# A change to a kernel

A Trainium2 kernel in raw Bass. Each change is traced through the code before it is run; then its result is given, and at the end why.

## The inputs

From the reference program:

~~~python
kernel_name = 'mk_seq_preln_d1_jaxref_r8_29f8b2'
~~~

The reference program's inputs, by name, type and shape:

~~~text
L0_attn_x: float32 [32, 256, 128]
L0_attn_in_proj_w: float32 [512, 128]
L0_attn_conv_w: float32 [256, 256, 4]
L0_attn_conv_b: float32 [256]
L0_attn_dt_w: float32 [256, 256]
L0_attn_dt_b: float32 [256]
L0_attn_A_log: float32 [256, 16]
L0_attn_D: float32 [256]
L0_attn_B_w: float32 [16, 256]
L0_attn_C_w: float32 [16, 256]
L0_attn_out_w: float32 [128, 256]
L0_ffn_sg_w: float32 [256, 128]
L0_ffn_su_w: float32 [256, 128]
L0_ffn_sd_w: float32 [128, 256]
L0_ffn_router_w: float32 [8, 128]
L0_ffn_routing_bias: float32 [8]
L0_ffn_wg: float32 [8, 256, 128]
L0_ffn_wu: float32 [8, 256, 128]
L0_ffn_wd: float32 [8, 128, 256]
~~~

## The kernel

This version passes the check below. Parts that the changes do not touch are left out, as marked.

~~~python
from contextlib import ExitStack
import numpy as np
import concourse.bass as bass
from concourse import mybir
F32 = mybir.dt.float32
BF16 = mybir.dt.bfloat16
I32 = mybir.dt.int32
U32 = mybir.dt.uint32
ALU = mybir.AluOpType
ACT = mybir.ActivationFunctionType
AX = mybir.AxisListType
P = 128
DM = 128
CH = 256
HALVES = CH // P
NS = 16
TAPS = 4
SEQ = 256
TOKENS = 32 * SEQ
TOK = 512
SPG = TOK // SEQ
CHUNKS = TOK // P
PAIRS = CHUNKS // 2
GROUPS = TOKENS // TOK
UNITS = GROUPS * NS
EXPERTS = 8
HID = 256
LN_EPS = 1e-5
STATE_EPS = 1e-6
CLIP = 5.0
DT_MIN = 1e-4
ALONE = 2
BATCHES = tuple((g, g + 1) for g in range(0, GROUPS - ALONE, 2)) + tuple((g,) for g in range(GROUPS - ALONE, GROUPS))
MOST = max(len(gs) for gs in BATCHES) * CHUNKS
ROUTED = tuple(2 * len(gs) * TOK // P + EXPERTS - 1 for gs in BATCHES)
SHARED = tuple(len(gs) * CHUNKS for gs in BATCHES)
MOST_ROUTED = max(ROUTED)
SLOTS = MOST_ROUTED * P
WROW = 3 * HID
KINDS = "pppsspspppppppss"
COMB_DVE = 4
DA_RING = 5
H_RING = 3
DB_BANKS = 3
C_RING = 6
C_LEAD = 3
DBT_RING = 3
DB_LEAD = 2
CLAMP_LEAD = 1
EXP_LEAD = 4
W_RING = 8
X1_RING = 6
ROUTE_RING = 5
ROUTE_OPS = 29
ROUTE_STEPS = 26
PE_SLOTS = (
# ... lines 57 to 60 left out
DVE_SLOTS = (
# ... lines 62 to 66 left out
ACT_SLOTS = (
# ... lines 68 to 70 left out
POOL_SLOTS = (
    "d C c C c", "ln1 S c d d", "S gate0 gate1 c c", "d d C S S", "c d ln2 C C", "C C c d c", "d S c S d",
    "C d S c S", "clip0 S c C S", "C d d C d", "c c S C S", "S clip1 d C c", "w0 w1 c C S", "c C S S d", "C d")
SP_SLOTS = (
    "c W T c W T", "W W W O W O", "c c c Y c T", "T O c O W Y", "Y W Y c T T", "W Y T c T O", "Y c O T c c",
    "W O Y Y O Y", "T Y W T W Y", "xl T W cs c c", "O O O c T Y", "T W T O Y W", "O W Y Y c O", "O Y O T")
PE_FIRST = (
# ... lines 78 to 81 left out
DVE_FIRST = (
# ... lines 83 to 85 left out
ACT_FIRST = (
# ... lines 87 to 89 left out
POOL_FIRST = (
    "c d S c S", "S c S d c", "d c S d S", "S c c d S", "d c S c d", "S c d d c", "clip0 c d d d", "S S w0 clip1 c",
    "c d w1 d c", "d S S d S", "c S")
SP_FIRST = (
    "c c c W W cs W", "T Y W c O Y Y", "Y T W T Y O O", "Y T O W xl c c", "O T O O T c W", "W O O W O W Y",
    "W W T Y c O Y", "T T T W c T c", "c Y Y Y c Y W", "T c T c O c O", "W O c W T T Y", "O Y T Y O")
PE_LAST = (
    "X h U X N", "U G yb0 X yb1", "N G op G xn2T", "X U X G N", "U logit N G U", "X N G U rank", "N U N X G",
    "U X N G G", "X N G U U", "X N X G U", "U N X G U", "X X N N G", "X N U G N", "X U N G U", "G")
DVE_LAST = (
    "yd0 C C yd1 C s0", "Q C P x1 C P", "C stats2 C Q P lg", "r P r Q r r", "r r r C r r", "r C s1 r r r",
    "Q r r Q r r", "r P Q Q P r", "P Q r r r r", "r Q r r P r", "r r C P Q P", "Q C P P P C", "Q C P Q C P",
    "C Q Q P C Q")
ACT_LAST = (
    "X e0 Y e1 V", "xn2T E V X X", "E X V X E", "Y V sig V E", "E E Y X V", "E Y V Y Y", "X Y E X E", "V Y Y E E",
    "V V X Y X", "E V X V Y", "X E X Y X", "Y E Y V V", "V X E Y X", "E V Y")
POOL_LAST = (
    "S S gate0", "gate1 C C", "S C C", "C S ln2", "S S S", "C S S", "C C S", "S S C", "C C C", "C S C", "S S C",
    "C S")
SP_LAST = (
    "T W T", "W O T", "T O W", "T O W", "O W O", "O W T", "W T T", "W O T", "T O W", "O O O", "T W W", "W T W",
    "O W W", "O T T", "T O O", "O W T")
MISC_STAGE = {"xnT": 1, "u0": 1, "u1": 1, "dt0": 1, "dt1": 1, "bc": 1, "z0": 1, "z1": 1,
              "cT": 1, "wT0": 1, "wT1": 1, "yb0": -1, "yb1": -1, "op": -1, "xn2T": -1, "logit": -1, "rank": -1}
MISC_REST = {"v0": "u0", "v1": "u1", "f0": "dt0", "f1": "dt1"}
STEPS = range(-1, GROUPS + 4)
SHARED_AT = 9
SCATTER_AT = 14
LAST_SCATTER = 4
ROUTED_LAG = 4
TAIL_LAG = 4
QUAD_SLOTS = 4
TAIL = NS * GROUPS + 1
TAIL_QUAD = 1
ACT_STORES = NS * GROUPS
TAIL_FETCH = 4
END_SLOTS = 14
END_FROM = NS * GROUPS - END_SLOTS
END_QUAD = 2
GATE_LAGS = (0, 1)
SILU_LAG = 1
UP_LAGS = (2, 2)
PROD_LAGS = (2, 3)
DOWN_LAGS = (3, 3)
EVAC_LAG = 3
TAIL_LAGS = (0, 0, 1, 1, 2, 2)
WEIGHT_LEAD = 2
XT_LEAD = 2
LOAD_LEAD = 5
GATHER_LAG = 4
def scatter_from(b):
    last = BATCHES[b][-1]
    return NS * (last + 1) + (LAST_SCATTER if last == GROUPS - 1 else SCATTER_AT)
def chunks_per_slot(b):
    return 1 if b < len(BATCHES) - 3 else 2
# ... lines 145 to 160 left out
ORDER = quad_order()
QUAD = {quad: at for at, (_, quad) in enumerate(ORDER)}
def bank_sets():
    sets, before, last = [], [], {}
    for at, (slot, _) in enumerate(ORDER):
        chosen = 0 if slot < TAIL else (sets[-1] + 1) % 3
        sets.append(chosen)
        before.append(last.get(chosen))
        last[chosen] = at
    return sets, before
BANK_SET, BEFORE = bank_sets()
def tiles_of_quad(quad):
    return 4 if quad[0] == "shared" else min(4, ROUTED[quad[1]] - 4 * quad[2])
def plan():
    due = {}
    def put(kind, slot, *args):
        due.setdefault((kind, slot), []).append(args)
# ... lines 178 to 214 left out
def group_of(k, offset):
    g = k + offset
    return g if 0 <= g < GROUPS else None
def batch_of(g):
    for b, gs in enumerate(BATCHES):
        if g == gs[-1]:
            return b
    return None
def place_of(g):
    for b, gs in enumerate(BATCHES):
        if g in gs:
            return b, g - gs[0]
def in_turn(tables, k):
    seen = {}
    for line in tables[0 if k < 0 else 1 if k < GROUPS else 2]:
        for name in line.split():
            yield name, NS * k + seen.get(name, 0)
            seen[name] = seen.get(name, 0) + 1
# ... lines 233 to 245 left out
def at_least(eng, sem, value):
    if value > 0:
        eng.wait_ge(sem, value)
ROUTED0 = tuple(sum(ROUTED[:b]) for b in range(len(BATCHES)))
XT0 = tuple(sum(-(-r // 4) for r in ROUTED[:b]) for b in range(len(BATCHES)))
TAIL_TILE = ROUTED0[-2]
def places_in(ring, wide):
    return ring * wide // WROW
SPARE = (places_in(DA_RING, HALVES * TOK) + places_in(DBT_RING, CHUNKS * CH) + places_in(2, HALVES * TOK)
         + places_in(C_RING, TOK))
def quad_of_routed(at):
    b = max(b for b in range(len(BATCHES)) if ROUTED0[b] <= at)
    return QUAD["routed", b, (at - ROUTED0[b]) // 4]
def routed_quad(at):
    b = max(b for b in range(len(BATCHES)) if XT0[b] <= at)
    return b, at - XT0[b]
def of_kind(kind, j):
    full, n = divmod(j, NS)
    return full * KINDS.count(kind) + KINDS[:n].count(kind)
def build(nc, x, w_in, w_z, w_conv, w_dt, w_bc, w_out, chan, w_router, b_router,
# ... lines 266 to 272 left out
    with ctx:
        def sb(name, shape, dtype=F32):
            return ctx.enter_context(nc.sbuf_tensor(name, shape, dtype))
        def pb(name, shape):
            return ctx.enter_context(nc.psum_tensor(name, shape, F32))
        def sem(name):
            return ctx.enter_context(nc.semaphore(name))
        ident = sb("ident", [P, P])
        square = sb("square", [P, P])
        tri = sb("tri", [P, P], BF16)
        ones_bf = sb("ones_bf", [P, P], BF16)
        rank = sb("rank", [P, EXPERTS])
        steps_of = sb("steps_of", [P, MOST])
        tile_no = sb("tile_no", [1, MOST_ROUTED])
        ones8 = sb("ones8", [P, EXPERTS])
        eps = sb("eps", [P, 1])
        neg_half = sb("neg_half", [P, CHUNKS])
        wtap = sb("wtap", [P, TAPS, CH])
        wz_sb = sb("wz_sb", [P, CH])
        wdt_sb = sb("wdt_sb", [P, HALVES, CH])
        wbc_sb = sb("wbc_sb", [P, HALVES, 2 * NS])
        wout_sb = sb("wout_sb", [P, HALVES, DM])
        wr_sb = sb("wr_sb", [P, EXPERTS])
        br_sb = sb("br_sb", [P, CHUNKS * EXPERTS])
        ws_sb = sb("ws_sb", [P, WROW])
        chan_sb = sb("chan_sb", [P, HALVES, NS + 3])
        A_sb = sb("A_sb", [P, HALVES, NS])
        amin = sb("amin", [P, 1])
        amin_all = sb("amin_all", [1, 1])
        flag = sb("flag", [1, 1], I32)
        x_sb = sb("x_sb", [P, 4, CHUNKS, DM])
        stats = sb("stats", [P, CHUNKS, 6])
        mv1 = sb("mv1", [P, CHUNKS, 2])
        rs1 = sb("rs1", [P, CHUNKS])
        nm1 = sb("nm1", [P, CHUNKS])
        xn = sb("xn", [P, CHUNKS, DM])
        xnT = sb("xnT", [P, SPG, TAPS - 1 + SEQ])
        u_sb = sb("u_sb", [P, 3, HALVES, TOK])
        dt_sb = sb("dt_sb", [P, 2, HALVES, TOK])
        w_sb = sb("w_sb", [P, HALVES, TOK])
        wT = sb("wT", [P, 2, CHUNKS, CH])
        bcT = sb("bcT", [P, 2, 2, CHUNKS, NS])
        c_rows = sb("c_rows", [CHUNKS * NS, P])
        sz = sb("sz", [P, 2, HALVES, TOK])
        dA = sb("dA", [P, DA_RING, HALVES, TOK])
        dBT = sb("dBT", [P, DBT_RING, CHUNKS, CH])
        h = sb("h", [P, H_RING, HALVES, TOK])
        c_wide = sb("c_wide", [P, C_RING, TOK])
        yT = sb("yT", [P, CHUNKS, CH])
        yz = sb("yz", [P, HALVES, TOK])
        x1 = sb("x1", [P, X1_RING, CHUNKS, DM])
        mv2 = sb("mv2", [P, CHUNKS, 2])
        rs2 = sb("rs2", [P, CHUNKS])
        nm2 = sb("nm2", [P, CHUNKS])
        xn2 = sb("xn2", [P, 4, CHUNKS, DM])
        xn2T = sb("xn2T", [P, 4, TOK])
        stage = dA[:].rearrange("p n h t -> p (n h t)")
        wconv_sb = stage[:, 0:HALVES * TAPS * CH].rearrange("p (h k c) -> p h k c", h=HALVES, k=TAPS)
        win_sb = stage[:, HALVES * TAPS * CH:HALVES * TAPS * CH + HALVES * DM].rearrange("p (h d) -> p h d", h=HALVES)
        logit = sb("logit", [P, MOST, EXPERTS])
        prob = sb("prob", [P, MOST, EXPERTS])
        hit = [sb(f"hit{j}", [P, MOST, EXPERTS]) for j in range(2)]
        key = sb("key", [P, MOST, EXPERTS])
        rest = sb("rest", [P, MOST, EXPERTS])
        both_hits = sb("both_hits", [P, MOST, EXPERTS], BF16)
        top = [sb(f"top{j}", [P, MOST]) for j in range(2)]
        win = sb("win", [P, MOST])
        share = sb("share", [P, MOST])
        weight = sb("weight", [P, ROUTE_RING, 2, MOST])
        full = sb("full", [P, EXPERTS, MOST])
        tiles_of = sb("tiles_of", [P, EXPERTS])
        ends = sb("ends", [P, EXPERTS])
        begins = sb("begins", [P, EXPERTS])
        place = sb("place", [P, MOST, EXPERTS])
        slot_f = sb("slot_f", [P, 2, MOST])
        slot = sb("slot", [P, ROUTE_RING, 2, MOST], U32)
        passed_ends = sb("passed_ends", [1, MOST_ROUTED, EXPERTS])
        expert_f = sb("expert_f", [1, MOST_ROUTED])
        expert_of = sb("expert_of", [1, ROUTE_RING, MOST_ROUTED], I32)
        xt = sb("xt", [P, 2, 4, DM])
        xT = sb("xT", [P, 2, 4, P])
# ... lines 354 to 362 left out
        def misc_bank(name, g):
            if misc_at[name, g] in at_start and misc_at[name, g] % 2:
                return p_gu[1][:].rearrange("p f t -> p (f t)")
            return p_misc[:]
        def misc_before(name, g):
            at = misc_at[name, g]
            return at - 2 if at in at_start else at - 1
# ... lines 370 to 374 left out
        def weights_of(at):
            if at < TAIL_TILE:
                return wring[:, at % W_RING], w_loaded[at % W_RING], 16 * (at // W_RING + 1)
            turn, place = divmod(at - TAIL_TILE, SPARE + W_RING)
            if place < SPARE:
                return spare[place], spare_loaded[place], 16 * (turn + 1)
            place = (TAIL_TILE + place - SPARE) % W_RING
            return wring[:, place], w_loaded[place], 16 * (len(range(place, TAIL_TILE, W_RING)) + turn + 1)
        def down_bank(at):
            into = p_gu[0][:].rearrange("p f t -> p (f t)") if ORDER[at][0] < TAIL else p_db[2][:]
            return into.rearrange("p (c d) -> p c d", c=4)
        def input_bank(j, half):
            return p_db[(HALVES * j + half) % DB_BANKS]
# ... lines 388 to 392 left out
        mixer_weights = sem("mixer_weights")
        consts = sem("consts")
        pool_passed = sem("pool_passed")
        ident_set = sem("ident_set")
# ... lines 397 to 410 left out
        ln1_stats = sem("ln1_stats")
        ln1_mv = sem("ln1_mv")
        ln1_step = sem("ln1_step")
        xn_ready = sem("xn_ready")
        misc_in_psum = sem("misc_in_psum")
        misc_emptied = sem("misc_emptied")
# ... lines 417 to 443 left out
        up_in_psum = sem("up_in_psum")
        silu_done = sem("silu_done")
        prod_done = sem("prod_done")
        down_in_psum = sem("down_in_psum")
        dn_emptied = sem("dn_emptied")
        ys_stored = [sem(f"ys_stored{j}") for j in range(2)]
        ysel_loaded = sem("ysel_loaded")
        comb_done = sem("comb_done")
        last_comb = sem("last_comb")
        last_loaded = [sem(f"last_loaded{c}") for c in range(CHUNKS)]
        comb_scaled = sem("comb_scaled")
        out_stored = [sem(f"out_stored{j}") for j in range(X1_RING)]
        mixer_loads = [(wz_sb[:], w_z), (wdt_sb[:], w_dt), (wbc_sb[:], w_bc),
                       (wout_sb[:], w_out), (wr_sb[:], w_router),
                       (br_sb[:], b_router.broadcast_to([P, CHUNKS * EXPERTS])), (ws_sb[:], w_shared)]
        CONSTS = 5 + EXPERTS + MOST + MOST_ROUTED
        TAP_USES = TAPS // 2
        block = ctx.enter_context(nc.Block())
        @block.sync
        def _(sp):
            sp.dma_start(x_sb[:, 0], x_v[0]).then_inc(x_loaded[0], 16)
            sp.dma_start(win_sb, w_in).then_inc(in_loaded, 16)
            sp.dma_start(chan_sb[:], chan).then_inc(chan_loaded, 16)
            for k in range(TAPS):
                sp.dma_start(wconv_sb[:, :, k], w_conv[:, :, k]).then_inc(tap_loaded[k], 16)
            for tile, src in mixer_loads:
                sp.dma_start(tile, src).then_inc(mixer_weights, 16)
            sp.dma_start(x_sb[:, 1], x_v[1]).then_inc(x_loaded[1], 16)
            sp.wait_ge(zeros_set, 1)
            zeros = ysel[:].rearrange("p j c d -> p (j c) d")
            for j in range(2):
                for first in range(0, MOST_ROUTED, 2 * CHUNKS):
                    rows = min(2 * CHUNKS, MOST_ROUTED - first)
                    sp.dma_start(xs[j][first * P:(first + rows) * P].rearrange("(r p) d -> p r d", p=P),
                                 zeros[:, 0:rows]).then_inc(xs_zeroed, 16)
            def load_x(k):
                g = group_of(k, 2)
                if g is None or g < 2:
                    return
                if g >= 4:
                    sp.wait_ge(misc_emptied, misc_at["op", g - 4])
                sp.dma_start(x_sb[:, g % 4], x_v[g]).then_inc(x_loaded[g % 4], 16)
            def store_rows(g):
                sp.wait_ge(misc_emptied, misc_at["cT", g])
                at_least(sp, times_c, HALVES * NS * (g - 1))
                sp.dma_start(row_sets[g % 2].rearrange("n (c t) -> c n t", c=CHUNKS), c_rows[:]).then_inc(rows_stored, 16)
            def load_c(j):
                if not 0 <= j < UNITS:
                    return
                g, n = divmod(j, NS)
                if n == 0:
                    sp.wait_ge(rows_stored, 16 * (g + 1))
                at_least(sp, times_c, HALVES * (j - C_RING + 1))
                sp.dma_start(c_wide[:, j % C_RING], row_sets[g % 2][n:n + 1].broadcast_to([P, TOK])
                             ).then_inc(c_loaded[j % C_RING], 16)
# ... lines 499 to 513 left out
            def load_tiles(b, q):
                at = XT0[b] + q
                n = min(4, ROUTED[b] - 4 * q)
                if q == 0:
                    sp.wait_ge(xs_stored[b % 2], 32 * sum(SHARED[c] for c in range(b % 2, b + 1, 2)))
                if at >= 2:
                    sp.wait_ge(misc_in_psum, misc_at[("xt",) + routed_quad(at - 2)])
                sp.dma_start(xt[:, at % 2, 0:n], xs[b % 2][4 * q * P:(4 * q + n) * P].rearrange(
                    "(j p) d -> p j d", p=P)).then_inc(xt_loaded[at % 2], 16)
            def store_tiles(b, q):
                at = XT0[b] + q
                n = min(4, ROUTED[b] - 4 * q)
                if q == 0 and b >= 2:
                    sp.wait_ge(ysel_loaded, 128 * sum(len(gs) for gs in BATCHES[:b - 1]))
                sp.wait_ge(dn_emptied, QUAD["routed", b, q] + 1)
                sp.dma_start(ys[b % 2][4 * q * P:(4 * q + n) * P].rearrange("(j p) d -> p j d", p=P),
                             yo[:, at % 2, 0:n]).then_inc(ys_stored[at % 2], 16)
            def store_out(g):
                if g == GROUPS - 1:
                    for c in range(CHUNKS):
                        sp.wait_ge(last_comb, 2 * c + 2)
                        sp.dma_start(out_v[g][:, c], x1[:, g % X1_RING, c]).then_inc(out_stored[g % X1_RING], 16)
                    return
                sp.wait_ge(comb_done, 2 * g + 2)
                sp.dma_start(out_v[g], x1[:, g % X1_RING]).then_inc(out_stored[g % X1_RING], 16)
            for k in STEPS:
                for name, u in in_turn((SP_FIRST, SP_SLOTS, SP_LAST), k):
# ... lines 541 to 549 left out
                    if name == "W":
                        for b, r in due.get(("weights", u), ()):
                            load_weights(b, r)
                    if name == "Y":
                        for b, q in due.get(("store", u), ()):
                            if u < ACT_STORES:
                                store_tiles(b, q)
                    if name == "O":
                        for g, in due.get(("out", u), ()):
                            store_out(g)
            for j in range(X1_RING):
                more = CHUNKS - 1 if j == (GROUPS - 1) % X1_RING else 0
                sp.wait_ge(out_stored[j], 16 * (len(range(j, GROUPS, X1_RING)) + more))
        @block.gpsimd
        def _(pool):
            def layer_norm(g, dst, src, mv, rs, nm, mv_done, stepped, done):
                pool.wait_ge(mv_done, CHUNKS * (g + 1))
                pool.tensor_scalar(rs[:], mv[:, :, 1], LN_EPS, 1.0, ALU.add, ALU.mult).then_inc(stepped, 1)
                pool.tensor_scalar(nm[:], mv[:, :, 0], -1.0, 0.0, ALU.mult, ALU.add).then_inc(stepped, 1)
                pool.wait_ge(stepped, 3 * g + 2)
                pool.tensor_tensor(rs[:], rs[:], neg_half[:], ALU.pow).then_inc(stepped, 1)
                pool.wait_ge(stepped, 3 * g + 3)
                for c in range(CHUNKS):
                    op = pool.tensor_scalar(dst[:, c], src[:, c], nm[:, c:c + 1], rs[:, c:c + 1],
                                            ALU.add, ALU.mult)
                op.then_inc(done, 1)
            pool.memset(neg_half[:], -0.5).then_inc(consts, 1)
            pool.memset(ident[:], 0.0).then_inc(ident_set, 1)
            pool.memset(xnT[:], 0.0).then_inc(consts, 1)
            pool.wait_ge(ident_set, 1)
            pool.affine_select(out=ident[:], in_=ident[:], compare_op=ALU.not_equal, fill=1.0,
                               base=0, pattern=[[-1, P]], channel_multiplier=1).then_inc(ident_ready, 1)
            pool.memset(eps[:], STATE_EPS).then_inc(eps_set, 1)
            pool.wait_ge(consts, 2)
            layer_norm(0, xn, x_sb[:, 0], mv1, rs1, nm1, ln1_mv, ln1_step, xn_ready)
            pool.memset(ysel[:], 0.0).then_inc(zeros_set, 1)
            pool.memset(square[:], 1.0).then_inc(tri_set, 1)
            pool.memset(ones_bf[:], 1.0).then_inc(consts, 1)
            pool.memset(ones8[:], 1.0).then_inc(consts, 1)
            for e in range(EXPERTS):
                pool.memset(rank[:, e:e + 1], float(EXPERTS - e)).then_inc(consts, 1)
            for c in range(MOST):
                pool.memset(steps_of[:, c:c + 1], float(c * P)).then_inc(consts, 1)
            for j in range(MOST_ROUTED):
                pool.memset(tile_no[:, j:j + 1], float(j)).then_inc(consts, 1)
            pool.wait_ge(tri_set, 1)
            pool.affine_select(out=tri[:], in_=square[:], compare_op=ALU.is_gt, fill=0.0,
                               base=0, pattern=[[1, P]], channel_multiplier=-1).then_inc(consts, 1)
            pool.wait_ge(tap_ready, TAP_USES)
            pool.memset(stage.rearrange("p (q t) -> p q t", t=SEQ)[:, :, 0:1], 0.0).then_inc(starts_zeroed, 1)
# ... lines 600 to 616 left out
            def state_input(j):
                if not 0 <= j < UNITS:
                    return
                g, n = divmod(j, NS)
                if KINDS[n] != "p":
                    return
                if n == KINDS.index("p"):
                    pool.wait_ge(misc_emptied, max(misc_at["wT1", g], misc_at["bc", g]))
                at_least(pool, db_by_pe, 2 * (j - DBT_RING) + 2)
                for c in range(CHUNKS):
                    op = pool.tensor_scalar(dBT[:, j % DBT_RING, c], wT[:, g % 2, c],
                                            bcT[:, g % 2, 0, c, n:n + 1], STATE_EPS, ALU.mult, ALU.add)
                op.then_inc(dbt_by_pool, 1)
            def clip_dt(g, half):
                pool.wait_ge(misc_emptied, misc_at[f"dt{half}", g])
                pool.tensor_scalar(dt_sb[:, g % 2, half], dt_sb[:, g % 2, half], 1.0, DT_MIN, ALU.min, ALU.max
                                   ).then_inc(dt_ready, 1)
            def weigh_u(g, half):
                pool.wait_ge(dt_ready, HALVES * g + half + 1)
                if half == 0:
                    at_least(pool, misc_in_psum, misc_at["wT1", g - 1] if g else 0)
                pool.tensor_tensor(w_sb[:, half], dt_sb[:, g % 2, half], u_sb[:, g % 3, half],
                                   ALU.mult).then_inc(w_ready, 1)
            def gate(g, half):
                pool.wait_ge(misc_emptied, misc_at[f"yb{half}", g])
                pool.tensor_tensor(yz[:, half], yz[:, half], sz[:, g % 2, half], ALU.mult).then_inc(yz_ready, 1)
            def scatter(b, c):
                if b == c == 0:
                    pool.wait_ge(xs_zeroed, 16 * 2 * -(-MOST_ROUTED // (2 * CHUNKS)))
                if c == 0:
                    pool.wait_ge(slot_ready, b + 1)
                    if b >= 2:
                        for q in range(2):
                            done = [a for a in range(XT0[b - 1]) if a % 2 == q]
                            pool.wait_ge(xt_loaded[q], 16 * len(done))
                g = BATCHES[b][c // CHUNKS]
                for j in range(2):
                    pool.indirect_dma_start(
                        out=xs[b % 2],
                        out_offset=bass.IndirectOffsetOnAxis(ap=slot[:, b % ROUTE_RING, j, c:c + 1], axis=0),
                        in_=xn2[:, g % 4, c % CHUNKS], in_offset=None).then_inc(xs_stored[b % 2], 16)
            def gather(g, c):
                b, m = place_of(g)
                if c == 0:
                    for q in range(2):
                        done = [a for a in range(XT0[b] + -(-ROUTED[b] // 4)) if a % 2 == q]
                        pool.wait_ge(ys_stored[q], 16 * len(done))
                    at_least(pool, comb_done, 2 * g)
                for j in range(2):
# ... lines 666 to 670 left out
            def add_routed(g, j):
                b, m = place_of(g)
                if j == 0:
                    pool.wait_ge(ysel_loaded, 128 * (g + 1))
                    pool.wait_ge(dn_emptied, QUAD["shared", g] + 1)
                    shares = weight[:, b % ROUTE_RING, :, CHUNKS * m:CHUNKS * (m + 1)]
                    pool.tensor_tensor(ysel[:], ysel[:], shares.rearrange("p j (c o) -> p j c o", o=1).broadcast_to(
                        [P, 2, CHUNKS, DM]), ALU.mult).then_inc(comb_scaled, 1)
                    pool.wait_ge(comb_scaled, g + 1)
                else:
                    pool.wait_ge(comb_done, 2 * g + 1)
                pool.tensor_tensor(x1[:, g % X1_RING], x1[:, g % X1_RING], ysel[:, j], ALU.add).then_inc(comb_done, 1)
            for k in STEPS:
                for name, u in in_turn((POOL_FIRST, POOL_SLOTS, POOL_LAST), k):
                    ahead, behind = group_of(k, 1), group_of(k, -1)
                    if name == "c":
                        clamp(u + CLAMP_LEAD)
                    if name == "d":
                        state_input(u + DB_LEAD)
                    if name == "ln1" and ahead is not None:
                        at_least(pool, misc_in_psum, misc_at["xnT", ahead - 1] if ahead else 0)
                        layer_norm(ahead, xn, x_sb[:, ahead % 4], mv1, rs1, nm1, ln1_mv, ln1_step, xn_ready)
                    if name == "ln2" and behind is not None:
                        if behind >= 4:
                            b = place_of(behind - 4)[0]
                            pool.wait_ge(xs_stored[b % 2], 32 * sum(SHARED[c] for c in range(b % 2, b + 1, 2)))
                        layer_norm(behind, xn2[:, behind % 4], x1[:, behind % X1_RING], mv2, rs2, nm2,
                                   ln2_mv, ln2_step, xn2_ready)
                    if name in ("clip0", "clip1") and ahead is not None:
                        clip_dt(ahead, int(name[4]))
                    if name in ("w0", "w1") and ahead is not None:
                        weigh_u(ahead, int(name[1]))
                    if name in ("gate0", "gate1") and behind is not None:
                        gate(behind, int(name[4]))
                    if name == "C":
                        for g, j in due.get(("comb", u), ()):
                            if g < GROUPS - COMB_DVE:
                                add_routed(g, j)
                    if name == "S":
                        for b, c in due.get(("scatter", u), ()):
                            scatter(b, c)
                        for g, c in due.get(("gather", u), ()):
                            gather(g, c)
        @block.scalar
        def _(act):
            act.wait_ge(chan_loaded, 16)
            act.activation(A_sb[:], chan_sb[:, :, 0:NS], ACT.Exp).then_inc(a_exp, 1)
            act.wait_ge(a_exp, 1)
            act.activation(A_sb[:], A_sb[:], ACT.Copy, scale=-1.0).then_inc(a_ready, 1)
            for j in range(TAP_USES):
                act.wait_ge(tap_in_psum, j + 1)
                act.activation(wtap[:, 2 * j:2 * j + 2], p_db[j][:].rearrange("p (k c) -> p k c", k=2),
                               ACT.Copy).then_inc(tap_ready, 1)
            act.wait_ge(a_ready, 1)
            act.wait_ge(consts, 2)
            act.wait_ge(eps_set, 1)
            def decays(j):
                if not 0 <= j < UNITS:
                    return
                g, n = divmod(j, NS)
                if n == 0:
                    act.wait_ge(dt_ready, HALVES * (g + 1))
                if j == 0:
                    act.wait_ge(starts_zeroed, 1)
                at_least(act, scan_done, 2 * (j - DA_RING) + 2)
                for half in range(HALVES):
                    src = dt_sb[:, g % 2, half].rearrange("p (s t) -> p s t", s=SPG)
                    dst = dA[:, j % DA_RING, half].rearrange("p (s t) -> p s t", s=SPG)
                    act.activation(dst[:, :, 1:], src[:, :, 1:], ACT.Exp,
                                   scale=A_sb[:, half, n:n + 1]).then_inc(exp_done, 1)
            def empty_misc(name, g):
# ... lines 742 to 775 left out
            def empty_xt(b, q):
                at = XT0[b] + q
                n = min(4, ROUTED[b] - 4 * q)
                act.wait_ge(misc_in_psum, misc_at["xt", b, q])
                if at >= 2:
                    act.wait_ge(up_in_psum, 2 * QUAD[("routed",) + routed_quad(at - 2)] + 2)
                act.activation(xT[:, at % 2, 0:n], p_misc[:, 0:n * P].rearrange("p (j t) -> p j t", j=n),
                               ACT.Copy).then_inc(misc_emptied, 1)
            def state_input(j):
                if not 0 <= j < UNITS:
                    return
                g, n = divmod(j, NS)
                if KINDS[n] != "s":
                    return
                if n == KINDS.index("s"):
                    act.wait_ge(misc_emptied, max(misc_at["wT1", g], misc_at["bc", g]))
                at_least(act, db_by_pe, 2 * (j - DBT_RING) + 2)
                for c in range(CHUNKS):
                    op = act.activation(dBT[:, j % DBT_RING, c], wT[:, g % 2, c], ACT.Identity,
                                        scale=bcT[:, g % 2, 0, c, n:n + 1], bias=eps[:])
                op.then_inc(dbt_by_act, 1)
            def empty_y(g, pair):
                act.wait_ge(y_in_psum, PAIRS * (NS * g + NS - 1) + pair + 1)
                if pair == 0:
                    at_least(act, misc_in_psum, misc_at["yb1", g - 1] if g else 0)
                act.activation(yT[:, 2 * pair:2 * pair + 2], p_y[pair][:], ACT.Copy).then_inc(y_emptied, 1)
            def router_probabilities(b):
                last = BATCHES[b][-1]
                n = SHARED[b]
                act.wait_ge(misc_emptied, misc_at["logit", last])
                at_least(act, slot_ready, b)
                act.activation(prob[:, 0:n], logit[:, 0:n], ACT.Sigmoid).then_inc(prob_ready, 1)
            def silu(quad):
                at = QUAD[quad]
                into, banks = hm_of[BANK_SET[at]], gu_banks[BANK_SET[at]]
                if BEFORE[at] is not None:
                    act.wait_ge(down_in_psum, BEFORE[at] + 1)
                elif BANK_SET[at]:
                    act.wait_ge(scan_done, HALVES * UNITS)
                for i in range(2):
                    n = min(2, tiles_of_quad(quad) - 2 * i) * P
                    act.wait_ge(gate_in_psum, 2 * at + i + 1)
                    act.activation(into[:, i, :, 0:n], banks[i][:, :, 0:n], ACT.Silu).then_inc(silu_done, 1)
            def empty_down(b, q):
                at = XT0[b] + q
                n = min(4, ROUTED[b] - 4 * q)
                act.wait_ge(down_in_psum, QUAD["routed", b, q] + 1)
                at_least(act, ys_stored[at % 2], 16 * (at // 2))
                act.activation(yo[:, at % 2, 0:n], down_bank(QUAD["routed", b, q])[:, 0:n], ACT.Copy).then_inc(dn_emptied, 1)
            def store_tiles(b, q):
                at = XT0[b] + q
                n = min(4, ROUTED[b] - 4 * q)
                if q == 0 and b >= 2:
                    act.wait_ge(ysel_loaded, 128 * sum(len(gs) for gs in BATCHES[:b - 1]))
                act.wait_ge(dn_emptied, QUAD["routed", b, q] + 1)
                act.dma_start(ys[b % 2][4 * q * P:(4 * q + n) * P].rearrange("(j p) d -> p j d", p=P),
                             yo[:, at % 2, 0:n]).then_inc(ys_stored[at % 2], 16)
# ... lines 833 to 858 left out
        def _(pe):
# ... lines 860 to 869 left out
            def inputs_by_channel(j, half):
                if not 0 <= j < UNITS:
                    return
                kind = KINDS[j % NS]
                pe.wait_ge(dbt_by_pool if kind == "p" else dbt_by_act, of_kind(kind, j) + 1)
                at_least(pe, times_c, HALVES * j + half + 1 - DB_BANKS)
                for c in range(CHUNKS):
                    mm = pe.transpose(input_bank(j, half)[:, c * P:(c + 1) * P],
                                      dBT[:, j % DBT_RING, c, half * P:(half + 1) * P], ident[:])
                mm.then_inc(db_by_pe, 1)
# ... lines 880 to 895 left out
            def convolve(g, half, part):
                for t in range(part * TAPS // 2, (part + 1) * TAPS // 2):
                    mm = pe.matmul(misc_bank(f"u{half}", g).rearrange("p (s t) -> p s t", s=SPG),
                                   wtap[:, t, half * P:(half + 1) * P], xnT[:, :, t:t + SEQ],
                                   start=t == 0, stop=t == TAPS - 1)
                return mm
            def finish_misc(name, g):
                half = int(name[-1])
                if name in ("u0", "u1"):
                    convolve(g, half, 1).then_inc(misc_in_psum, 1)
                else:
                    pe.wait_ge(misc_emptied, misc_at["u1", g])
                    pe.matmul(misc_bank(name, g), wdt_sb[:, 1, half * P:(half + 1) * P], u_sb[:, g % 3, 1],
                              start=False, stop=True).then_inc(misc_in_psum, 1)
            def use_misc(name, g):
# ... lines 911 to 923 left out
                if name == "xnT":
                    pe.wait_ge(xn_ready, g + 1)
                    for c in range(CHUNKS):
                        mm = pe.transpose(bank[:, c * P:(c + 1) * P], xn[:, c], ident[:])
                if name == "op":
                    pe.wait_ge(yz_ready, 2 * (g + 1))
# ... lines 930 to 940 left out
                if name == "xn2T":
                    pe.wait_ge(xn2_ready, g + 1)
                    for c in range(CHUNKS):
                        mm = pe.transpose(bank[:, c * P:(c + 1) * P], xn2[:, g % 4, c], ident[:])
                if name in ("dt0", "dt1"):
                    half = int(name[2])
# ... lines 947 to 956 left out
                if name == "rank":
                    b = batch_of(g)
                    n = SHARED[b]
                    if b == 0:
                        pe.wait_ge(consts, CONSTS)
                    pe.wait_ge(route_step, ROUTE_STEPS * b + 13)
                    flat = both_hits[:].rearrange("p c e -> p (c e)")
# ... lines 964 to 991 left out
            def turn_tiles(b, q):
                at = XT0[b] + q
                at_least(pe, misc_emptied, misc_at["xt", b, q] - 1)
                pe.wait_ge(xt_loaded[at % 2], 16 * (at // 2 + 1))
                for j in range(min(4, ROUTED[b] - 4 * q)):
                    mm = pe.transpose(p_misc[:, j * P:(j + 1) * P], xt[:, at % 2, j], ident[:])
                mm.then_inc(misc_in_psum, 1)
            def tiles(quad, i):
                if quad[0] == "shared":
                    return [(ws_sb[:], xn2T[:, quad[1] % 4, 2 * i * P:(2 * i + 2) * P], slice(0, 2 * P))]
                _, b, r = quad
                found = []
                for t in range(2 * i, min(2 * i + 2, tiles_of_quad(quad))):
                    at = ROUTED0[b] + 4 * r + t
                    found.append((weights_of(at)[0], xT[:, (XT0[b] + r) % 2, t], slice((t - 2 * i) * P, (t - 2 * i + 1) * P)))
                return found
# ... lines 1008 to 1033 left out
            def up(quad, i):
                pe.wait_ge(silu_done, 2 * QUAD[quad] + i + 1)
                banks = gu_banks[BANK_SET[QUAD[quad]]]
                for w, tokens, cols in tiles(quad, i):
                    for half in range(2):
                        mm = pe.matmul(banks[i][:, half, cols], w[:, HID + half * P:HID + (half + 1) * P], tokens,
                                       start=True, stop=True)
                mm.then_inc(up_in_psum, 1)
# ... lines 1042 to 1083 left out
        def _(dve):
            def norm_stats(g, src, mv, stats_done, mv_done):
                for c in range(CHUNKS):
                    dve.bn_stats(stats[:, c], src[:, c]).then_inc(stats_done, 1)
                dve.wait_ge(stats_done, CHUNKS * (g + 1))
                for c in range(CHUNKS):
                    dve.bn_aggr(mv[:, c], stats[:, c]).then_inc(mv_done, 1)
            dve.wait_ge(x_loaded[0], 16)
            norm_stats(0, x_sb[:, 0], mv1, ln1_stats, ln1_mv)
# ... lines 1093 to 1097 left out
            dve.tensor_scalar(flag[:], amin_all[:], -CLIP, None, ALU.is_lt).then_inc(flag_ready, 1)
            dve.wait_ge(consts, CONSTS)
            def scan_state(j, half):
                if not 0 <= j < UNITS:
                    return
                if half == 0:
                    dve.wait_ge(clamp_done, j + 1)
                dve.wait_ge(db_by_pe, 2 * j + half + 1)
                dve.tensor_tensor_scan(input_bank(j, half)[:], dA[:, j % DA_RING, half], input_bank(j, half)[:], 0.0,
                                       ALU.mult, ALU.add).then_inc(scan_done, 1)
            def multiply_states(j, half):
                if not 0 <= j < UNITS:
                    return
                dve.wait_ge(scan_done, HALVES * j + half + 1)
                if half == 0:
                    at_least(dve, y_in_psum, PAIRS * (j - H_RING + 1))
                    dve.wait_ge(c_loaded[j % C_RING], 16 * (j // C_RING + 1))
                dve.tensor_tensor(h[:, j % H_RING, half], input_bank(j, half)[:], c_wide[:, j % C_RING], ALU.mult
                                  ).then_inc(times_c, 1)
            def add_residual(g):
                dve.wait_ge(misc_in_psum, misc_at["op", g])
                at_least(dve, out_stored[g % X1_RING], 16 * (g // X1_RING))
                dve.tensor_tensor(x1[:, g % X1_RING], p_misc[:].rearrange("p (c d) -> p c d", c=CHUNKS),
                                  x_sb[:, g % 4], ALU.add).then_inc(misc_emptied, 1)
            def skip_input(g, half):
                dve.wait_ge(misc_in_psum, misc_at[f"yb{half}", g])
                at_least(dve, misc_in_psum, misc_at["op", g - 1] if g else 0)
                dve.scalar_tensor_tensor(yz[:, half], u_sb[:, g % 3, half], chan_sb[:, half, NS + 2:NS + 3],
                                         p_misc[:], ALU.mult, ALU.add).then_inc(misc_emptied, 1)
            def logits(g):
                m = CHUNKS * place_of(g)[1]
                if m == 0:
                    at_least(dve, prob_ready, place_of(g)[0])
                dve.wait_ge(misc_in_psum, misc_at["logit", g])
                dve.tensor_tensor(logit[:, m:m + CHUNKS].rearrange("p c e -> p (c e)"),
                                  p_misc[:, 0:CHUNKS * EXPERTS], br_sb[:], ALU.add).then_inc(misc_emptied, 1)
            def route(b, n):
                size, tiles = SHARED[b], ROUTED[b]
# ... lines 1136 to 1156 left out
                if n < 11 and pick == 0:
                    dve.tensor_reduce(top[j][:, 0:size], src[:, 0:size], AX.X, ALU.max).then_inc(route_step, 1)
                if n < 11 and pick == 1:
                    dve.tensor_tensor(key[:, 0:size], src[:, 0:size], top[j][:, 0:size].rearrange(
                        "p (c o) -> p c o", o=1).broadcast_to(wide), ALU.is_equal).then_inc(route_step, 1)
                if n < 11 and pick == 2:
                    dve.tensor_tensor(key[:, 0:size], key[:, 0:size], rank[:].rearrange(
                        "p (o e) -> p o e", o=1).broadcast_to(wide), ALU.mult).then_inc(route_step, 1)
                if n < 11 and pick == 3:
                    dve.tensor_reduce(win[:, 0:size], key[:, 0:size], AX.X, ALU.max).then_inc(route_step, 1)
# ... lines 1167 to 1169 left out
                if n == 5:
                    dve.scalar_tensor_tensor(rest[:, 0:size], hit[0][:, 0:size], -2.0, prob[:, 0:size],
                                             ALU.mult, ALU.add).then_inc(route_step, 1)
                if n == 11:
                    dve.tensor_tensor(win[:, 0:size], top[0][:, 0:size], top[1][:, 0:size], ALU.add
# ... lines 1175 to 1188 left out
                if n == 17:
                    dve.tensor_reduce(tiles_of[:], full[:, :, 0:size], AX.X, ALU.add).then_inc(route_step, 1)
                if n == 18:
                    dve.tensor_tensor_scan(ends[:], ones8[:], tiles_of[:], 0.0, ALU.mult, ALU.add).then_inc(route_step, 1)
                if n == 19:
                    dve.tensor_tensor(begins[:], ends[:], tiles_of[:], ALU.subtract).then_inc(route_step, 1)
                if n == 20:
                    dve.scalar_tensor_tensor(place[:, 0:size], begins[:].rearrange("p (o e) -> p o e", o=1).broadcast_to(wide),
                                             float(P), p_misc[:, 0:size * EXPERTS].rearrange("p (c e) -> p c e", c=size),
                                             ALU.mult, ALU.add).then_inc(misc_emptied, 1)
                if n in (21, 23):
                    dve.tensor_tensor(key[:, 0:size], place[:, 0:size], hit[(n - 21) // 2][:, 0:size], ALU.mult
                                      ).then_inc(route_step, 1)
                if n in (22, 24):
                    dve.tensor_reduce(slot_f[:, (n - 22) // 2, 0:size], key[:, 0:size], AX.X, ALU.add).then_inc(route_step, 1)
                if n == 25:
                    dve.tensor_copy(slot[:, ring, :, 0:size], slot_f[:, :, 0:size]).then_inc(slot_ready, 1)
# ... lines 1206 to 1209 left out
                if n == 27:
                    dve.tensor_reduce(expert_f[:, 0:tiles], passed_ends[:, 0:tiles], AX.X, ALU.add).then_inc(route_step, 1)
                if n == 28:
                    dve.tensor_scalar(expert_of[:, ring, 0:tiles], expert_f[:, 0:tiles], float(EXPERTS - 1), None, ALU.min
                                      ).then_inc(experts_ready, 1)
            def product(quad, i):
                n = min(2, tiles_of_quad(quad) - 2 * i) * P
                dve.wait_ge(up_in_psum, 2 * QUAD[quad] + i + 1)
                product_of = hm_of[BANK_SET[QUAD[quad]]][:, i, :, 0:n]
                dve.tensor_tensor(product_of, gu_banks[BANK_SET[QUAD[quad]]][i][:, :, 0:n], product_of, ALU.mult
                                  ).then_inc(prod_done, 1)
            def add_shared(g):
                dve.wait_ge(down_in_psum, QUAD["shared", g] + 1)
                dve.tensor_tensor(x1[:, g % X1_RING], down_bank(QUAD["shared", g])[:], x1[:, g % X1_RING], ALU.add).then_inc(dn_emptied, 1)
            def add_routed(g, j):
                b, m = place_of(g)
# ... lines 1226 to 1236 left out
            def add_last():
                g = GROUPS - 1
                b, m = place_of(g)
                dve.wait_ge(dn_emptied, QUAD["shared", g] + 1)
                for c in range(CHUNKS):
                    cc = CHUNKS * m + c
                    dve.wait_ge(last_loaded[c], 32)
                    for j in range(2):
                        at_least(dve, last_comb, 2 * c + j)
                        dve.scalar_tensor_tensor(x1[:, g % X1_RING, c], ysel[:, j, c], weight[:, b % ROUTE_RING, j, cc:cc + 1],
                                                 x1[:, g % X1_RING, c], ALU.mult, ALU.add).then_inc(last_comb, 1)
            for k in STEPS:
                ahead, behind = group_of(k, 1), group_of(k, -1)
                routed = None if behind is None else batch_of(behind)
                for name, u in in_turn((DVE_FIRST, DVE_SLOTS, DVE_LAST), k):
# ... lines 1252 to 1255 left out
                    if name == "stats1" and ahead is not None:
                        dve.wait_ge(x_loaded[ahead % 4], 16 * (ahead // 4 + 1))
                        at_least(dve, xn_ready, ahead)
                        norm_stats(ahead, x_sb[:, ahead % 4], mv1, ln1_stats, ln1_mv)
# ... lines 1260 to 1263 left out
                    if name == "stats2" and behind is not None:
                        dve.wait_ge(misc_emptied, misc_at["op", behind])
                        at_least(dve, xn2_ready, behind)
                        norm_stats(behind, x1[:, behind % X1_RING], mv2, ln2_stats, ln2_mv)
# ... lines 1268 to 1284 left out
_OUT = "out_dram"
def kernel(**inputs):
# ... lines 1287 to 1290 left out
    def parts(m):
        return m.reshape((m.shape[0] // P, P) + m.shape[1:]).swapaxes(0, 1)
    def network(gate, up, down):
        halves = down.T.reshape(2, P, DM).transpose(1, 0, 2).reshape(P, 2 * DM)
        return np.concatenate([gate.T, up.T, halves], axis=1)
    w_in = a["L0_attn_in_proj_w"]
    arrays = {
# ... lines 1298 to 1307 left out
        "b_router": np.tile(a["L0_ffn_routing_bias"], CHUNKS)[None],
# ... lines 1309 to 1314 left out
    for name, arr in arrays.items():
        arr = np.ascontiguousarray(arr)
        feed[f"{name}_dram"] = arr
        args.append(nc.dram_tensor(f"{name}_dram", arr.shape, mybir.dt.from_np(arr.dtype),
                                   kind="ExternalInput").ap())
    out = nc.dram_tensor(_OUT, (TOKENS, DM), F32, kind="ExternalOutput").ap()
    scratch = [nc.dram_tensor(f"{name}_dram", (SLOTS, DM), F32, kind="Internal").ap()
               for name in ("xs0", "xs1", "ys0", "ys1")]
    scratch += [nc.dram_tensor(f"{name}_dram", (NS, TOK), F32, kind="Internal").ap() for name in ("rows0", "rows1")]
# ... lines 1324 to 1327 left out
~~~

## The check

Each version is built for the chip and then run in the instruction-level simulator with its race detector on. The run must end, and the outputs must be finite and agree with the reference within bounds. A version can fail by a data race, a semaphore race, a deadlock, NaN or inf, wrong values, a read of memory that it has not written, or a refusal by the build. The simulator fills memory that was never written with NaN and refuses most reads of bytes that still belong to an earlier tile.

## Change 1, to the kernel above

~~~diff
--- before.py
+++ after.py
@@ -286,7 +286,6 @@
         tile_no = sb("tile_no", [1, MOST_ROUTED])
         ones8 = sb("ones8", [P, EXPERTS])
         eps = sb("eps", [P, 1])
-        neg_half = sb("neg_half", [P, CHUNKS])
         wtap = sb("wtap", [P, TAPS, CH])
         wz_sb = sb("wz_sb", [P, CH])
         wdt_sb = sb("wdt_sb", [P, HALVES, CH])
@@ -304,7 +303,6 @@
         stats = sb("stats", [P, CHUNKS, 6])
         mv1 = sb("mv1", [P, CHUNKS, 2])
         rs1 = sb("rs1", [P, CHUNKS])
-        nm1 = sb("nm1", [P, CHUNKS])
         xn = sb("xn", [P, CHUNKS, DM])
         xnT = sb("xnT", [P, SPG, TAPS - 1 + SEQ])
         u_sb = sb("u_sb", [P, 3, HALVES, TOK])
@@ -323,7 +321,6 @@
         x1 = sb("x1", [P, X1_RING, CHUNKS, DM])
         mv2 = sb("mv2", [P, CHUNKS, 2])
         rs2 = sb("rs2", [P, CHUNKS])
-        nm2 = sb("nm2", [P, CHUNKS])
         xn2 = sb("xn2", [P, 4, CHUNKS, DM])
         xn2T = sb("xn2T", [P, 4, TOK])
         stage = dA[:].rearrange("p n h t -> p (n h t)")
@@ -456,7 +453,7 @@
         mixer_loads = [(wz_sb[:], w_z), (wdt_sb[:], w_dt), (wbc_sb[:], w_bc),
                        (wout_sb[:], w_out), (wr_sb[:], w_router),
                        (br_sb[:], b_router.broadcast_to([P, CHUNKS * EXPERTS])), (ws_sb[:], w_shared)]
-        CONSTS = 5 + EXPERTS + MOST + MOST_ROUTED
+        CONSTS = 4 + EXPERTS + MOST + MOST_ROUTED
         TAP_USES = TAPS // 2
         block = ctx.enter_context(nc.Block())
         @block.sync
@@ -562,26 +559,22 @@
                 sp.wait_ge(out_stored[j], 16 * (len(range(j, GROUPS, X1_RING)) + more))
         @block.gpsimd
         def _(pool):
-            def layer_norm(g, dst, src, mv, rs, nm, mv_done, stepped, done):
+            def layer_norm(g, dst, src, mv, rs, mv_done, stepped, done):
                 pool.wait_ge(mv_done, CHUNKS * (g + 1))
-                pool.tensor_scalar(rs[:], mv[:, :, 1], LN_EPS, 1.0, ALU.add, ALU.mult).then_inc(stepped, 1)
-                pool.tensor_scalar(nm[:], mv[:, :, 0], -1.0, 0.0, ALU.mult, ALU.add).then_inc(stepped, 1)
-                pool.wait_ge(stepped, 3 * g + 2)
-                pool.tensor_tensor(rs[:], rs[:], neg_half[:], ALU.pow).then_inc(stepped, 1)
-                pool.wait_ge(stepped, 3 * g + 3)
+                pool.tensor_scalar(rs[:], mv[:, :, 1], LN_EPS, -0.5, ALU.add, ALU.pow).then_inc(stepped, 1)
+                pool.wait_ge(stepped, g + 1)
                 for c in range(CHUNKS):
-                    op = pool.tensor_scalar(dst[:, c], src[:, c], nm[:, c:c + 1], rs[:, c:c + 1],
-                                            ALU.add, ALU.mult)
+                    op = pool.tensor_scalar(dst[:, c], src[:, c], mv[:, c, 0:1], rs[:, c:c + 1],
+                                            ALU.subtract, ALU.mult)
                 op.then_inc(done, 1)
-            pool.memset(neg_half[:], -0.5).then_inc(consts, 1)
             pool.memset(ident[:], 0.0).then_inc(ident_set, 1)
             pool.memset(xnT[:], 0.0).then_inc(consts, 1)
             pool.wait_ge(ident_set, 1)
             pool.affine_select(out=ident[:], in_=ident[:], compare_op=ALU.not_equal, fill=1.0,
                                base=0, pattern=[[-1, P]], channel_multiplier=1).then_inc(ident_ready, 1)
             pool.memset(eps[:], STATE_EPS).then_inc(eps_set, 1)
-            pool.wait_ge(consts, 2)
-            layer_norm(0, xn, x_sb[:, 0], mv1, rs1, nm1, ln1_mv, ln1_step, xn_ready)
+            pool.wait_ge(consts, 1)
+            layer_norm(0, xn, x_sb[:, 0], mv1, rs1, ln1_mv, ln1_step, xn_ready)
             pool.memset(ysel[:], 0.0).then_inc(zeros_set, 1)
             pool.memset(square[:], 1.0).then_inc(tri_set, 1)
             pool.memset(ones_bf[:], 1.0).then_inc(consts, 1)
@@ -689,12 +682,12 @@
                         state_input(u + DB_LEAD)
                     if name == "ln1" and ahead is not None:
                         at_least(pool, misc_in_psum, misc_at["xnT", ahead - 1] if ahead else 0)
-                        layer_norm(ahead, xn, x_sb[:, ahead % 4], mv1, rs1, nm1, ln1_mv, ln1_step, xn_ready)
+                        layer_norm(ahead, xn, x_sb[:, ahead % 4], mv1, rs1, ln1_mv, ln1_step, xn_ready)
                     if name == "ln2" and behind is not None:
                         if behind >= 4:
                             b = place_of(behind - 4)[0]
                             pool.wait_ge(xs_stored[b % 2], 32 * sum(SHARED[c] for c in range(b % 2, b + 1, 2)))
-                        layer_norm(behind, xn2[:, behind % 4], x1[:, behind % X1_RING], mv2, rs2, nm2,
+                        layer_norm(behind, xn2[:, behind % 4], x1[:, behind % X1_RING], mv2, rs2,
                                    ln2_mv, ln2_step, xn2_ready)
                     if name in ("clip0", "clip1") and ahead is not None:
                         clip_dt(ahead, int(name[4]))
@@ -722,7 +715,7 @@
                 act.activation(wtap[:, 2 * j:2 * j + 2], p_db[j][:].rearrange("p (k c) -> p k c", k=2),
                                ACT.Copy).then_inc(tap_ready, 1)
             act.wait_ge(a_ready, 1)
-            act.wait_ge(consts, 2)
+            act.wait_ge(consts, 1)
             act.wait_ge(eps_set, 1)
             def decays(j):
                 if not 0 <= j < UNITS:
~~~

### Trace

1. The diff, hunk by hunk.
   - `neg_half` [P, CHUNKS], `nm1` and `nm2` are dropped from SBUF.
   - `CONSTS` goes from 5 + ... to 4 + ....
   - `layer_norm` loses `nm`. It has one `rs` instruction (`ALU.add`, then `ALU.pow` with -0.5) and waits `stepped >= g + 1`. The four normalising instructions read `mv[:, c, 0:1]` with `ALU.subtract`.
   - The `neg_half` memset and its `consts` increment go.
   - Pool's early wait becomes `consts >= 1`.
   - The three calls of `layer_norm` lose an argument.
   - ACT's early wait becomes `consts >= 1`.

2. Removed tensors. Printed uses of `neg_half` were the memset and the pow instruction; both are gone. Printed uses of `nm1` and `nm2` were the calls and the body; all are changed. Each tensor took 4 fp32 values, 16 bytes a partition, so SBUF use only falls. The new signature has eight parameters, `g, dst, src, mv, rs, mv_done, stepped, done`. The first call passes `0, xn, x_sb[:, 0], mv1, rs1, ln1_mv, ln1_step, xn_ready`, which is eight in the right order. The `ahead` and `behind` calls match as well.

3. Count on `consts`. The increments now are `xnT` (1), `ones_bf` (2), `ones8` (3), then EXPERTS for `rank`, MOST for `steps_of`, MOST_ROUTED for `tile_no`, and one for `tri`. The fixed ones are `xnT`, `ones_bf`, `ones8` and `tri`, which makes 4. `CONSTS = 4 + EXPERTS + MOST + MOST_ROUTED` is exactly reached, so PE's rank wait and DVE's `dve.wait_ge(consts, CONSTS)` are met only after the last constant.

4. Can the wait for 1 be met by another increment than that of `xnT`? Pool issues `pool.memset(xnT[:], 0.0).then_inc(consts, 1)` and no other `consts` increment before its own `pool.wait_ge(consts, 1)`. The memset of `ones_bf` stands behind that wait and behind `layer_norm(0, ...)`. The value 1 therefore always means that `xnT` is zeroed. ACT's wait for 1 carries the same meaning: the old value 2 covered `neg_half` and `xnT`, and ACT never used `neg_half`. The printed waits on `consts` agree; left-out lines on PE, ACT and DVE might hold another, which the page does not show.

5. Count on `stepped`. There is one increment per call. For `ln1_step`, the call before the loop has g = 0 and raises it to 1 against a wait of 1. `POOL_FIRST` names no `ln1`, so k = -1 does not repeat group 0. At k = 0, `ahead` = 1: value 2, wait 2. The last is `ahead` = GROUPS - 1 = 15 at k = 14: value 16, wait 16. At k = 15 `ahead` is None. For `ln2_step`, `POOL_SLOTS` at k = 0 has `behind` None; k = 1 gives g = 0, value 1, wait 1; `POOL_LAST` at k = 16 gives g = 15, value 16, wait 16. At k = 17 and later `behind` is None. No wait is short and none can be met early, since each increment has its own wait before the next.

6. Read after write of `rs`. The sole writer is `pool.tensor_scalar(rs[:], mv[:, :, 1], LN_EPS, -0.5, ...)` with its increment attached to the instruction, and the four readers stand behind the wait for g + 1. The intermediate value stays inside the instruction, so the second step that the old code separated has vanished. The data is settled before it becomes a scalar operand.

7. Write after read of `rs` by the next call. For `rs1`, DVE's `stats1` waits `xn_ready >= ahead`, so `ln1_mv` for group g rises only after the last normalising instruction of group g - 1, and Pool waits `mv_done >= CHUNKS * (g + 1)` before writing. For `rs2`, `xn2_ready >= behind` does the same. For g = 1: `xn_ready` 1, then bn_aggr, `ln1_mv` 8, then the write.

8. The riskiest change: `mv` is now read by all four normalising instructions, where it was formerly finished with at the second small instruction. Can DVE overwrite it with the next group's mean during those reads? DVE's writers are `dve.bn_aggr(mv[:, c], stats[:, c])` inside `norm_stats`. Before group 1 DVE runs `at_least(dve, xn_ready, ahead)` with 1. `xn_ready` is raised by `op.then_inc(done, 1)` on c = 3 only. Does completion at c = 3 cover c = 0 to 2? The Trainium skill's GPSIMD reference says that each core starts its next share when it has finished its share of the previous one, and that an instruction completes only when all eight cores have finished. The shares of c = 0 to 2 on each core thus precede c = 3, and the increment covers all four reads.

9. Middle and last trips of the same place. At `ahead` = 8 DVE waits `xn_ready >= 8`, which group 7 supplies; at 15 it waits for 15. For `mv2`, `stats2` waits `xn2_ready >= behind`: 0 at first, when nothing has yet read `mv2`, then 7 at g = 7 and 15 at g = 15. No bank or ring index is involved. The longer life of `mv` fits within the span that these waits already guard.

10. Does `mv` hold all four means at the first read? `ln1_mv` is raised once for each `bn_aggr`, four a group, and Pool waits for 4 at g = 0. Every `mv[:, c, 0]` and `mv[:, c, 1]` is written by DVE before that.

11. Could the longer hold add a cycle? No new wait was added; DVE still waits for `xn_ready`, and Pool for `ln1_mv`. The set of edges shrinks.

12. Operand legality. `mv[:, c, 0:1]` is [P, 1] fp32 in SBUF, like `nm[:, c:c + 1]` before, and shares fp32 with `rs[:, c:c + 1]`. All operands are in SBUF, so Pool's ban on PSUM is not met. `ALU.pow` was already run on Pool, though in the two-tensor form; here it is the second operation of a scalar instruction. The Trainium skill does not say whether that form takes pow; this remains the one open legality question, and nothing printed speaks against it.

13. Values. Old: (var + 1e-5) * 1.0, then to the power -0.5. New: (var + 1e-5) to the power -0.5. The variance is non-negative, so the base is positive and no NaN arises. Old: (x + (-mean)) * rstd. New: data minus scalar, (x - mean) * rstd, the same sign. At x = 3, mean = 1, rstd = 0.5 both give 1.

14. Neighbours on Pool. The wait for `ident_set` still precedes `affine_select`; `eps` keeps `eps_set`. Nothing that the dropped memset ordered is still read.

15. Weighing. The counts on `consts` and `stepped` agree, and the values are equal. The riskiest new access is the late read of `mv`, closed by `at_least(dve, xn_ready, ahead)` and `at_least(dve, xn2_ready, behind)`. The remaining doubt is the scalar form of pow on Pool and unseen `consts` waits. The forecast is that the version passes.

Verdict before the run: it passes the check (chance of passing: 90 in 100).

### Result

The version was refused by the build.

~~~text
AssertionError: tensor_scalar on nc.gpsimd: op0=add and op1=pow must each be one of bypass, add, subtract, mult, max, min, is_equal, is_gt, is_ge, is_le, is_lt, the Pool engine's TENSOR_SCALAR op set (neuron-cc: NCC_IXCG966 "Instruction engine check failed (Pool)"; a bit-vector op pair is a Vector-engine-only form there, NCC_IBIR766). not_equal and the bit-vector ops run on nc.vector.tensor_scalar; divide, pow, mod and abs_max on neither engine's tensor_scalar
  line 1317, in kernel: build(nc, *args, *scratch, out)
  line 560, in build: @block.gpsimd
  line 577, in _: layer_norm(0, xn, x_sb[:, 0], mv1, rs1, ln1_mv, ln1_step, xn_ready)
  line 564, in layer_norm: pool.tensor_scalar(rs[:], mv[:, :, 1], LN_EPS, -0.5, ALU.add, ALU.pow).then_inc(stepped, 1)
~~~

## Trying a fix

The build refuses `pool.tensor_scalar(rs[:], mv[:, :, 1], LN_EPS, -0.5, ALU.add, ALU.pow)` in `layer_norm`: op1=pow is outside Pool's TENSOR_SCALAR set. Step 12 left this question open. The first call, for group 0, already stops it. The change caused this by folding the power into the scalar form. The message allows pow in neither engine's `tensor_scalar`, so moving the instruction to DVE would not help. The passing version ran pow as Pool's `tensor_tensor`, which needs `neg_half` as an operand. A repair must restore that tensor and the split. With its memset counted again, `CONSTS` starts at 5, and Pool and ACT must wait for 2 to cover `xnT`. Two increments a call give waits of 2g+1 and 2g+2. The direct mean subtraction uses the allowed subtract and mult, so it stays.

~~~diff
--- before.py
+++ after.py
@@ -287,4 +287,5 @@
         ones8 = sb("ones8", [P, EXPERTS])
         eps = sb("eps", [P, 1])
+        neg_half = sb("neg_half", [P, CHUNKS])
         wtap = sb("wtap", [P, TAPS, CH])
         wz_sb = sb("wz_sb", [P, CH])
@@ -454,5 +455,5 @@
                        (wout_sb[:], w_out), (wr_sb[:], w_router),
                        (br_sb[:], b_router.broadcast_to([P, CHUNKS * EXPERTS])), (ws_sb[:], w_shared)]
-        CONSTS = 4 + EXPERTS + MOST + MOST_ROUTED
+        CONSTS = 5 + EXPERTS + MOST + MOST_ROUTED
         TAP_USES = TAPS // 2
         block = ctx.enter_context(nc.Block())
@@ -562,10 +563,13 @@
             def layer_norm(g, dst, src, mv, rs, mv_done, stepped, done):
                 pool.wait_ge(mv_done, CHUNKS * (g + 1))
-                pool.tensor_scalar(rs[:], mv[:, :, 1], LN_EPS, -0.5, ALU.add, ALU.pow).then_inc(stepped, 1)
-                pool.wait_ge(stepped, g + 1)
+                pool.tensor_scalar(rs[:], mv[:, :, 1], LN_EPS, 1.0, ALU.add, ALU.mult).then_inc(stepped, 1)
+                pool.wait_ge(stepped, 2 * g + 1)
+                pool.tensor_tensor(rs[:], rs[:], neg_half[:], ALU.pow).then_inc(stepped, 1)
+                pool.wait_ge(stepped, 2 * g + 2)
                 for c in range(CHUNKS):
                     op = pool.tensor_scalar(dst[:, c], src[:, c], mv[:, c, 0:1], rs[:, c:c + 1],
                                             ALU.subtract, ALU.mult)
                 op.then_inc(done, 1)
+            pool.memset(neg_half[:], -0.5).then_inc(consts, 1)
             pool.memset(ident[:], 0.0).then_inc(ident_set, 1)
             pool.memset(xnT[:], 0.0).then_inc(consts, 1)
@@ -574,5 +578,5 @@
                                base=0, pattern=[[-1, P]], channel_multiplier=1).then_inc(ident_ready, 1)
             pool.memset(eps[:], STATE_EPS).then_inc(eps_set, 1)
-            pool.wait_ge(consts, 1)
+            pool.wait_ge(consts, 2)
             layer_norm(0, xn, x_sb[:, 0], mv1, rs1, ln1_mv, ln1_step, xn_ready)
             pool.memset(ysel[:], 0.0).then_inc(zeros_set, 1)
@@ -716,5 +720,5 @@
                                ACT.Copy).then_inc(tap_ready, 1)
             act.wait_ge(a_ready, 1)
-            act.wait_ge(consts, 1)
+            act.wait_ge(consts, 2)
             act.wait_ge(eps_set, 1)
             def decays(j):
~~~

Pow returns to the form that the passing kernel ran, and every other Pool scalar pair here is in the allowed set. The `consts` counts match the passing kernel again. Each `stepped` semaphore rises by 2 a call and ends at 32 after 16 groups, matching its last wait. SBUF use stays below the passing version, since `nm1` and `nm2` remain removed. The remaining risk is the longer read of `mv`, which the waits on `xn_ready` and `xn2_ready` cover. Chance of passing: 94 in 100.

The patched version passed the check.

The run confirms that the build accepts the split and the direct mean subtraction, and that counts and values pass; the patched version was not run on a chip. The patch cures the fault for the check. It gives up dropping `neg_half` and the single `rs` instruction. "A repair must restore that tensor" is too strong: a [P, 1] constant, broadcast, could feed `tensor_tensor`. "Every other Pool scalar pair here" reaches only printed lines; `clamp` is left out.

## Why change 1 failed

The rule comes from the message: each op of a `tensor_scalar` on `nc.gpsimd` has to be in the set of that instruction form on that engine. The kernel before the change kept to it in `layer_norm` by giving `tensor_scalar` only `ALU.add` and `ALU.mult` and taking the power in a separate `tensor_tensor`. The refusal falls while the kernel is being built, before any semaphore or value matters.

On a chip. The build refuses this version, so no program exists and nothing reaches a chip.

The trace in hindsight. Step 12 asked the right question about the right line, then left it at "nothing printed speaks against it", and step 15 forecast a pass over it. `ALU.pow` in a `tensor_tensor` on Pool was weak support for `ALU.pow` in a `tensor_scalar`, since an instruction form can have its own op set.

The printed code did hold a hint. The passing kernel kept a tensor filled with -0.5, a memset, an extra instruction and an extra wait to take this power, and its `tensor_scalar` carried an idle `1.0, ALU.mult` as second op. A scalar form with pow would have made all that needless. That is a hint and no proof; the rule itself is printed only in the message.

Steps 8 and 9, which decide the late `mv` reads, hold: `xn_ready` and `xn2_ready` guard them. The patched version keeps those reads and passes.

To carry over. When an edit gives a Pool `tensor_scalar` a new op, as its first or its second, check that op against the set for that instruction form and engine; its use in another form on the same engine does not establish it.
